# A change to a kernel

A Trainium2 kernel in raw Bass. Each change is traced through the code before it is run; then its result is given, and at the end why.

## The inputs

The reference program's inputs, by name, type and shape:

~~~text
x: float32 [6250, 256]
src: int32 [100000]
dst: int32 [100000]
edge_attr_20: float32 [100000, 20]
L0_gnn_Wf1: float32 [20, 256]
L0_gnn_bf1: float32 [256]
L0_gnn_Wf2: float32 [256, 256]
L0_gnn_bf2: float32 [256]
L0_gnn_Wu1: float32 [256, 256]
L0_gnn_bu1: float32 [256]
L0_gnn_Wu2: float32 [256, 256]
L0_gnn_bu2: float32 [256]
L0_gnn_gamma: float32 [256]
L0_gnn_beta: float32 [256]
L0_mix_Wqkv: float32 [256, 768]
L0_mix_Wproj: float32 [256, 256]
L0_mix_bproj: float32 [256]
L0_mix_ln_g: float32 [256]
L0_mix_ln_b: float32 [256]
L0_mix_Wg1: float32 [256, 64]
L0_mix_bg1: float32 [64]
L0_mix_Wg2: float32 [64, 256]
L0_mix_bg2: float32 [256]
L0_ffn_W_fx: float32 [256, 512]
L0_ffn_b_fx: float32 [512]
L0_ffn_W_x: float32 [256, 512]
L0_ffn_b_x: float32 [512]
L0_ffn_W_slice: float32 [64, 64]
L0_ffn_b_slice: float32 [64]
L0_ffn_W_q: float32 [64, 64]
L0_ffn_W_k: float32 [64, 64]
L0_ffn_W_v: float32 [64, 64]
L0_ffn_W_out: float32 [512, 256]
L0_ffn_b_out: float32 [256]
L0_ffn_temperature: float32 [1, 8, 1, 1]
~~~

## The kernel

This version passes the check below. Parts that the changes do not touch are left out, as marked.

~~~python
from contextlib import ExitStack
import concourse.bass as bass
from concourse import mybir
from concourse.alu_op_type import AluOpType as ALU
F32 = mybir.dt.float32
F32R = mybir.dt.float32r
I32 = mybir.dt.int32
ACT = mybir.ActivationFunctionType
X = mybir.AxisListType.X
ds = bass.ds
P = 128
NODES, C = 6250, 256
CB = C // P
NT = -(-NODES // P)
TAIL = NODES - (NT - 1) * P
NPAD = NT * P
GT = 7
NG = NT // GT
# ... lines 19 to 22 left out
EC = ET * P
NCH = 2 * -(-EDGES // (2 * EC))
EPAD = NCH * EC
# ... lines 26 to 31 stand in the diff
FH, FD, FG = 8, 64, 64
HG = FH * FG
HGB = HG // P
EPS = 1e-5
BIAS_ROWS = 33
XW = C + 2
def tail_cols(s, h):
    return max(0, min(HC, NODES - (NG - 1) * GC - h * HC))
def rows_of(t):
    return TAIL if isinstance(t, int) and t == NT - 1 else P
# ... lines 42 to 45 left out
class Moments:
    def __init__(self, sb, name):
        self.raw = sb(name + "_raw", [P, NT, 6], F32)
        self.mean = sb(name + "_mean", [P, NT], F32)
        self.rstd = sb(name + "_rstd", [P, NT], F32)
        self.tmp = sb(name + "_tmp", [P, 3, NT], F32)
def combine_moments(nc, dve, m, t0, n, step, base):
# ... lines 53 to 55 left out
    nc.vector.tensor_tensor(s, half(1), half(4), ALU.add).then_inc(step, 1)
    nc.vector.tensor_tensor(d, half(1), half(4), ALU.subtract).then_inc(step, 1)
    nc.vector.tensor_tensor(q, half(2), half(5), ALU.add).then_inc(step, 1)
    dve.wait_ge(step, base + 3)
    nc.vector.tensor_scalar(cut(m.mean), s, 0.5, None, ALU.mult).then_inc(step, 1)
    nc.vector.scalar_tensor_tensor(out=d, in0=d, scalar=0.25, in1=d, op0=ALU.mult,
                                   op1=ALU.mult).then_inc(step, 1)
    nc.vector.tensor_scalar(q, q, 1.0 / C, EPS, ALU.mult, ALU.add).then_inc(step, 1)
# ... lines 64 to 69 stand in the diff
    xn = sb("xn_a", [P, NT, C], F32)
    ones_f = sb("ones_f", [BIAS_ROWS, P], F32)
    x_in = [sem(f"x_in{k}") for k in range(len(parts))]
    tail_clear = sem("a_tail_clear")
    stats = sem("a_stats")
    step = sem("a_step")
# ... lines 76 to 80 left out
    zero_ready = sem("a_zero_ready")
    filled = sem("a_filled")
    ones_filled = sem("a_ones_filled")
    weights_in = sem("a_weights_in")
# ... lines 85 to 91 stand in the diff
        @block.sync
        def _(sp):
            for k, (t0, n) in enumerate(parts[:-1]):
                sp.dma_start(x[:, t0:t0 + n, :], split_rows(g.x_dram, t0, n)).then_inc(x_in[k], 16)
            sp.wait_ge(tail_clear, 1)
            sp.dma_start(x[0:TAIL, NT - 1, :], g.x_dram[(NT - 1) * P:NODES, :]).then_inc(x_in[last], 16)
            for k, (t0, n) in enumerate(parts):
# ... lines 99 to 109 stand in the diff
            nc.gpsimd.memset(g.ident[:], 0.0).then_inc(filled, 1)
            nc.gpsimd.memset(g.earlier[:], 1.0).then_inc(filled, 1)
            pool.wait_ge(filled, 2)
            nc.gpsimd.affine_select(out=g.ident[:], in_=g.ident[:], compare_op=ALU.not_equal, fill=1.0,
                                    base=0, pattern=[[-1, P]], channel_multiplier=1)
            nc.gpsimd.affine_select(out=g.earlier[:], in_=g.earlier[:], compare_op=ALU.is_gt, fill=0.0,
                                    base=0, pattern=[[-1, P]], channel_multiplier=1)
            nc.gpsimd.iota(g.trash_i[:], pattern=[[0, 1]], base=TRASH, channel_multiplier=1)
        @block.scalar
        def _(act):
            with nc.allow_non_contiguous_dma(reason="bias columns: a few hundred elements"):
                for t, src in g.weights:
                    act.dma_start(t[:], src).then_inc(weights_in, 16)
            act.wait_ge(bias_clear, len(g.biases))
# ... lines 124 to 129 stand in the diff
                nc.scalar.activation(m.rstd[:, t0:t0 + n], m.rstd[:, t0:t0 + n], ACT.Sqrt).then_inc(std_ready, 1)
            act.wait_ge(weights_in, 16 * len(g.weights))
        @block.vector
        def _(dve):
            nc.vector.memset(x[:, NT - 1, :], 0.0).then_inc(tail_clear, 1)
            for whole, _, _ in g.biases:
                nc.vector.memset(whole[:], 0.0).then_inc(bias_clear, 1)
            nc.vector.memset(ones_f[:], 1.0).then_inc(ones_filled, 1)
            dve.wait_ge(ones_filled, 1)
            nc.vector.tensor_copy(g.ones2[:], ones_f[:])
            def gather_stats(k):
                t0, n = parts[k]
                dve.wait_ge(x_in[k], 16)
                for t in range(t0, t0 + n):
                    nc.vector.bn_stats(m.raw[:, t, :], x[:, t, :]).then_inc(stats, 1)
                dve.wait_ge(stats, t0 + n)
                combine_moments(nc, dve, m, t0, n, step, MOMENT_STEPS * k)
                dve.wait_ge(step, MOMENT_STEPS * (k + 1))
                dve.sem_inc(var_ready, 1)
            def normalise(k):
                t0, n = parts[k]
                dve.wait_ge(std_ready, k + 1)
                nc.vector.reciprocal(m.rstd[:, t0:t0 + n], m.rstd[:, t0:t0 + n]).then_inc(rstd_ready, 1)
                dve.wait_ge(rstd_ready, k + 1)
                for t in range(t0, t0 + n):
                    nc.vector.tensor_scalar(xn[:, t, :], x[:, t, :], m.mean[:, t:t + 1],
                                            m.rstd[:, t:t + 1], ALU.subtract, ALU.mult).then_inc(xn_ready, 1)
            for k in range(len(parts)):
                gather_stats(k)
                if k:
                    normalise(k - 1)
            normalise(last)
            dve.wait_ge(bias_in, 32 * len(g.biases))
            for k, (whole, halves, _) in enumerate(g.biases):
                low = slice(BIAS_ROWS - 1, BIAS_ROWS)
                nc.vector.tensor_copy(halves[:], whole[:]).then_inc(halved, 1)
                dve.wait_ge(halved, k + 1)
                nc.vector.tensor_tensor(halves[low, :], whole[low, :], halves[low, :].bitcast(F32), ALU.subtract)
# ... lines 168 to 215 left out
def is_first(v):
    return isinstance(v, int) and v == 0
def pair_tiles(k):
    return range(2 * k, min(2 * k + 2, GT))
def messages_and_attention(nc, sem, sb, g):
# ... lines 221 to 253 left out
    attr_rounded = sem("e_attr_rounded")
# ... lines 255 to 267 left out
    added = [sem(f"e_added{k}") for k in range(TABLES)]
    passed = sem("e_passed")
    xn = sb("xn_stage", [P, GT, C], F32)
    res = sb("res_stage", [P, GT, C], F32)
# ... lines 272 to 284 left out
    step = sem("m_step")
# ... lines 286 to 298 left out
    def along(eng, chunk, scores=None, gram=None, context=None, output=None):
# ... lines 300 to 318 left out
    with nc.Block() as block:
        @block.sync
        def _(sp):
# ... lines 322 to 345 left out
            def store_res(s):
                sp.wait_ge(res_ready, 4 * s + 4)
                sp.dma_start(split_rows(g.res_dram, s * GT, GT), res[:]).then_inc(res_out, 16)
            def load_x(s):
                if not is_first(s):
                    sp.wait_ge(res_out, 16 * s)
                if isinstance(s, int) and s == NG - 1:
                    sp.dma_start(res[:, 0:GT - 1, :], split_rows(g.x_dram, s * GT, GT - 1)).then_inc(x_in, 16)
                    sp.dma_start(res[0:TAIL, GT - 1, :], g.x_dram[(NT - 1) * P:NODES, :]).then_inc(x_in, 16)
                else:
                    sp.dma_start(res[:], split_rows(g.x_dram, s * GT, GT)).then_inc(x_in, 16)
            def output(s, slot):
# ... lines 358 to 360 left out
                if slot == 12 and not (isinstance(s, int) and s == NG - 1):
# ... lines 362 to 372 left out
        @block.gpsimd
        def _(pool):
            def gather(i, p):
                c = 2 * i + p
                pool.wait_ge(idx_ready, c + 1)
                if not is_first(i):
                    pool.wait_ge(msg_ready, PAIRS * (c - 1))
                pool.sem_inc(passed, 1)
                for t in range(ET):
                    nc.gpsimd.indirect_dma_start(
                        gathered[p][:, t, :], None, g.xn_dram,
                        bass.IndirectOffsetOnAxis(ap=dst_idx[p][:, t:t + 1], axis=0)
                    ).then_inc(rows_in[p][t // PAIRS], 16)
                    yield
            def chunk(i, p, last, work):
                c = 2 * i + p
                ahead = None if last else gather(i + p, 1 - p)
                for t in range(ET):
                    if ahead:
                        next(ahead)
                    if t == 0:
                        pool.wait_ge(out_ready, c + 1)
# ... lines 395 to 401 stand in the diff
                        g.sums_dram[k], bass.IndirectOffsetOnAxis(ap=out_idx[p][:, t:t + 1], axis=0),
                        summed[p][:, t, :], None, compute_op=ALU.add).then_inc(added[k], 16)
# ... lines 404 to 410 stand in the diff
        @block.tensor
        def _(pe):
            T = nc.tensor
            def hidden(i, p, h):
                c = 2 * i + p
                pe.wait_ge(attr_ready, 2 * c + h + 1)
                for f in range(CB):
                    if not (is_first(c) and h == 0):
# ... lines 419 to 421 left out
            def filt(i, p, j):
# ... lines 423 to 426 left out
                if not (is_first(c) and j < 2):
# ... lines 428 to 435 left out
            def merge(i, p, j):
# ... lines 437 to 439 left out
                if not (is_first(c) and j == 0):
# ... lines 441 to 492 left out
            def gram(s, slot):
# ... lines 494 to 496 left out
                if 4 <= slot < 4 + GT:
# ... lines 498 to 500 left out
                    rows = rows_of(s * GT + t)
# ... lines 502 to 504 left out
                if 5 <= slot < 5 + GT:
# ... lines 506 to 509 left out
                    rows = rows_of(s * GT + t)
# ... lines 511 to 578 left out
        def _(act):
            A = nc.scalar
            def silu(i, p, h):
# ... lines 582 to 585 left out
                for f in range(CB):
                    A.activation(hidT[:, h, f, :], hps[f][:], ACT.Silu, bias=g.bf1[:, f:f + 1]).then_inc(hid_ready, 1)
            def copy_sums(i, p, j):
# ... lines 589 to 593 left out
                A.activation(summed[p][:, ds(2 * j, 2), :], sps[:].rearrange("p (t c) -> p t c", c=C),
                             ACT.Copy).then_inc(sum_ready, 1)
# ... lines 596 to 609 left out
            def copy_turned(dst, c0, n):
                A.activation(dst[:, :, ds(c0, n * P)].rearrange("p f (t n) -> p f t n", n=P),
                             bankT[:, 0:n * C].rearrange("p (t f n) -> p f t n", f=CB, n=P),
                             ACT.Copy).then_inc(t_free, 1)
            def scores(s, slot):
# ... lines 615 to 617 left out
                if isinstance(s, int) and s == NG - 1 and slot == 14:
                    act.wait_ge(var_ready, 1)
                    A.activation(m.rstd[:], m.rstd[:], ACT.Sqrt).then_inc(std_ready, 1)
            def gram(s, slot):
                if slot < 4:
                    h, f = slot // CB, slot % CB
                    n = tail_cols(s, h) if isinstance(s, int) and s == NG - 1 else HC
                    if is_first(s):
# ... lines 626 to 628 left out
                    A.activation(turnedT[:, f, ds(h * HC, n)], bankK[:, 0:n], ACT.Exp, bias=g.neg_k_max[:, f:f + 1],
                                 accum_out=g.k_sum[:, f, ds(2 * s + h, 1)]).then_inc(k_free, 1)
            def output(s, slot):
# ... lines 632 to 637 left out
                if 5 <= slot < 7:
                    h = slot - 5
                    act.wait_ge(k_made, k0 + h + 1)
                    A.activation(hid[:, ds(h * HC, HC)], bankK[0:GH, 0:HC], ACT.Gelu,
                                 bias=g.bg1f[:, 0:1]).then_inc(k_free, 1)
                if 7 <= slot < 11:
                    j = slot - 7
                    h, f = j // CB, j % CB
# ... lines 646 to 651 stand in the diff
            copy_sums(NCH // 2 - 1, 1, 3)
        @block.vector
        def _(dve):
            V = nc.vector
            def split_attr(i, p, h):
                c = 2 * i + p
                dve.wait_ge(attr_in[h], 48 * (c + 1))
                if not is_first(c):
                    dve.wait_ge(hid_made, 2 * (c - 1) + h + 1)
                V.tensor_copy(attr_parts[:, h, :], attr[:, h, :]).then_inc(attr_rounded, 1)
                dve.wait_ge(attr_rounded, 2 * c + h + 1)
                V.tensor_tensor(attr_parts[64:SPAN, h, :], attr[64:SPAN, h, :],
                                attr_parts[64:SPAN, h, :].bitcast(F32), ALU.subtract).then_inc(attr_ready, 1)
            def dst_columns(i, p):
                V.tensor_copy(dst_idx[p][:], dst_all[:, ds((2 * i + p) * ET, ET)]).then_inc(idx_ready, 1)
            def equal(i, p, j):
                c = 2 * i + p
                if j == 0:
                    dve.wait_ge(row_in[p], 16 * i + 16)
                    if not is_first(i):
                        dve.wait_ge(sum_made, PAIRS * (c - 1))
                for t in range(2 * j, 2 * j + 2):
# ... lines 674 to 676 left out
                    op = V.scalar_tensor_tensor(out=rank_scr[:, t, :], in0=row, scalar=col, in1=g.earlier[:],
                                                op0=ALU.is_equal, op1=ALU.mult, accum_out=rank[:, t:t + 1])
                op.then_inc(same_ready, 1)
            def out_rows(i, p):
                c = 2 * i + p
                dve.wait_ge(same_ready, PAIRS * c + PAIRS)
                V.scalar_tensor_tensor(out=redirect[:], in0=rank[:], scalar=0.0, in1=to_trash[:, ds(c * ET, ET)],
                                       op0=ALU.is_gt, op1=ALU.mult).then_inc(redirected, 1)
# ... lines 685 to 689 left out
            def message(i, p, j):
# ... lines 691 to 696 left out
                V.tensor_tensor(msg[:, j % 2, :, :], fps[j % 2][:].rearrange("p (t c) -> p t c", c=C),
                                gathered[p][:, ds(2 * j, 2), :], ALU.mult).then_inc(msg_ready, 1)
# ... lines 699 to 710 left out
            def scores(s, slot):
# ... lines 712 to 729 left out
                if slot == 10:
                    dve.wait_ge(k_made, K_FOLD + 1)
                    V.tensor_tensor(g.bg1f[:], bankK[0:GH, 0:1], g.bg1[:], ALU.add).then_inc(k_free, 1)
                    for b in range(CB):
                        V.tensor_scalar(g.wg1f[:, b, :], g.wg1[:, b, :], g.ln_g[:, b:b + 1], None,
                                        ALU.mult).then_inc(folded, 1)
# ... lines 736 to 740 left out
                if slot == 13:
                    dve.wait_ge(stats, NT)
                    combine_moments(nc, dve, m, 0, NT, step, 0)
                    dve.wait_ge(step, MOMENT_STEPS)
                    dve.sem_inc(var_ready, 1)
            def gram(s, slot):
                if is_first(s) and slot == 0:
                    dve.wait_ge(std_ready, 1)
                if 4 <= slot < 4 + GT:
                    t = slot - 4
                    rows = rows_of(s * GT + t)
                    dve.wait_ge(t_made, T_GRAM + GT * s + t + 1)
                    dve.wait_ge(gram_made, 1 + GT * s + max(t - 1, 0))
                    V.tensor_copy(e_node[0:rows, t % 2, :], bankT[0:rows, 0:C]).then_inc(node_ready, 1)
                    dve.wait_ge(node_ready, GT * s + t + 1)
                    dve.sem_inc(t_free, 1)
            def context():
                dve.wait_ge(std_ready, 1)
                V.reciprocal(m.rstd[:], m.rstd[:]).then_inc(rstd_ready, 1)
                dve.wait_ge(gram_made, 1 + NT)
# ... lines 761 to 768 left out
                for f in range(CB):
                    V.scalar_tensor_tensor(out=ctx_m[:, f, :], in0=bankK[:, ds(f * P, P)],
                                           scalar=g.k_inv[:, f:f + 1], in1=g.head_mask[:],
                                           op0=ALU.mult, op1=ALU.mult).then_inc(stage, 1)
# ... lines 773 to 777 left out
            def output(s, slot):
                t0, k0 = T_OUT + T_OUT_PER * s, K_OUT + K_OUT_PER * s
                if slot < 4:
# ... lines 781 to 784 left out
                    for n, t in enumerate(pair_tiles(slot)):
                        op = V.tensor_scalar(xhat[:, slot % 2, n, :], xn[:, t, :], m.mean[:, ds(s * GT + t, 1)],
                                             m.rstd[:, ds(s * GT + t, 1)], ALU.subtract, ALU.mult)
                    op.then_inc(xhat_ready, 1)
                if 4 <= slot < 8:
                    k = slot - 4
                    if k == 0:
                        dve.wait_ge(x_in, 16 * (s + 1) + (16 if isinstance(s, int) and s == NG - 1 else 0))
                    tiles = pair_tiles(k)
                    here = slice(tiles[0], tiles[-1] + 1)
                    V.tensor_tensor(res[:, here, :], res[:, here, :], xn[:, here, :], ALU.add).then_inc(presum_ready, 1)
                if 8 <= slot < 12:
# ... lines 797 to 801 left out
                    V.tensor_tensor(cols, bankT[:, 0:HC], cols, ALU.mult).then_inc(t_free, 1)
                if slot >= 12:
# ... lines 804 to 808 left out
                    V.tensor_tensor(res[:, here, :], bankK[:, 0:len(tiles) * C].rearrange("p (t c) -> p t c", c=C),
                                    res[:, here, :], ALU.add).then_inc(res_ready, 1)
                    dve.wait_ge(res_ready, 4 * s + k + 1)
                    dve.sem_inc(k_free, 1)
            dve.sem_inc(t_free, 1)
# ... lines 814 to 826 stand in the diff
            V.tensor_tensor(wf1_parts[32:64, :], wf1_raw[32:64, :], wf1_parts[32:64, :].bitcast(F32),
                            ALU.subtract).then_inc(wf1_ready, 1)
            split_attr(0, 0, 0)
# ... lines 830 to 834 left out
def update_nodes(nc, sem, sb, g):
    w = g.w
    wx_t = sb("wx_t", [FD, FH, C], F32)
    w_slice = sb("w_slice", [FD, FG], F32)
    b_x = sb("b_x", [FD, FH], F32)
    b_slice = sb("b_slice", [1, FG], F32)
    temp = sb("temp", [P, FH], F32)
    inv_temp = sb("inv_temp", [P, FH], F32)
# ... lines 843 to 848 stand in the diff
    step = sem("u_step")
    root = sem("u_root")
# ... lines 851 to 857 left out
    turned = sem("u_turned")
# ... lines 859 to 868 left out
    part = [[sb(f"part{p}{k}", [P, GT, C], F32) for k in range(TABLES)] for p in range(2)]
# ... lines 870 to 882 left out
    heads = lambda ap: ap.rearrange("p (h n) -> p h n", h=FH)
    wide = lambda ap, n: ap.unsqueeze(2).to_broadcast([n, FH, FG])
    with nc.Block() as block:
        @block.sync
        def _(sp):
            for s in range(NG):
                if s >= 2:
                    sp.wait_ge(turned, 4 * (s - 1))
                for k in range(TABLES):
                    sp.dma_start(part[s % 2][k][:], split_rows(g.sums_dram[k], s * GT, GT)).then_inc(parts_in[s % 2], 16)
            sp.dma_start(g.res[:], split_rows(g.res_dram, 0, NT)).then_inc(res_in, 16)
        @block.tensor
        def _(pe):
            pe.wait_ge(weights_in, 16 * len(weights))
            for s in range(NG):
                pe.wait_ge(agg_ready, s + 1)
                for k in range(4):
# ... lines 900 to 905 left out
                    mm.then_inc(turned, 1)
# ... lines 907 to 942 left out
        def _(act):
# ... lines 944 to 953 left out
            for s in range(NG):
                for k in range(4):
                    n = 2 if k < 3 else 1
                    act.wait_ge(turned, 4 * s + k + 1)
                    if s:
                        act.wait_ge(hid_made, 4 * s)
                    nc.scalar.activation(
                        aggT[:, :, ds(k * 2 * P, n * P)].rearrange("p f (t n) -> p f t n", n=P),
                        turn[k % 2][:, 0:n * C].rearrange("p (t f n) -> p f t n", f=CB, n=P),
                        ACT.Copy).then_inc(turn_copied, 1)
# ... lines 964 to 978 left out
            act.wait_ge(step, MOMENT_STEPS)
            nc.scalar.activation(m.rstd[:], m.rstd[:], ACT.Sqrt).then_inc(root, 1)
        @block.vector
        def _(dve):
            def fold_slices():
                dve.wait_ge(fold, 5)
                dve.wait_ge(folded, 1)
                nc.vector.tensor_tensor(heads(bias[:]), heads(g.ps[2][0:1, :]),
                                        b_slice[:].unsqueeze(1).to_broadcast([1, FH, FG]), ALU.add).then_inc(fold, 1)
                dve.wait_ge(fold, 6)
# ... lines 989 to 995 stand in the diff
                nc.vector.tensor_copy(g.logit_bias[:], spread[:]).then_inc(fold, 1)
                dve.wait_ge(fold, 9)
                low = slice(BIAS_ROWS - 1, BIAS_ROWS)
                nc.vector.tensor_tensor(g.logit_bias[low, :], spread[low, :], g.logit_bias[low, :].bitcast(F32),
                                        ALU.subtract)
# ... lines 1001 to 1012 left out
            nc.vector.reciprocal(inv_temp[:], temp[:]).then_inc(fold, 1)
# ... lines 1014 to 1035 left out
            nc.vector.tensor_tensor(scale[:], g.gamma[:], sd[:], ALU.mult).then_inc(chain, 1)
            dve.wait_ge(chain, 6)
            nc.vector.tensor_tensor(shift[:], mv[:, :, 0], scale[:], ALU.mult).then_inc(chain, 1)
            dve.wait_ge(chain, 7)
            nc.vector.tensor_tensor(shift[:], g.beta[:], shift[:], ALU.subtract).then_inc(chain, 1)
            dve.wait_ge(res_in, 16)
            for s in range(NG):
                for k in range(4):
                    n = 2 if k < 3 else 1
                    dve.wait_ge(back_made, 4 * s + k + 1)
                    here = g.res[:, ds(s * GT + 2 * k, n), :]
# ... lines 1047 to 1049 left out
                    for t in range(s * GT + 2 * k, s * GT + 2 * k + n):
                        nc.vector.bn_stats(m.raw[:, t, :], g.res[:, t, :]).then_inc(row_stats, 1)
            dve.wait_ge(row_stats, NT)
            combine_moments(nc, dve, m, 0, NT, step, 0)
            dve.wait_ge(root, 1)
# ... lines 1055 to 1063 stand in the diff
    exp_ready = sem("h_exp_ready")
    sum_ready = sem("h_sum_ready")
    inv_ready = sem("h_inv_ready")
    w_ready = sem("h_w_ready")
# ... lines 1068 to 1076 stand in the diff
    tps = g.ps[0]
    lps = [g.ps[1], g.ps[2]]
    wps = g.ps[3]
# ... lines 1080 to 1087 stand in the diff
        whole = (NT - 2) // RING
        with eng.Fori(1, whole) as i:
            for r in range(RING):
                step(RING * i + r, r)
        for t in range(RING * whole, NT):
            step(t, t % RING)
    with nc.Block() as block:
        @block.tensor
        def _(pe):
# ... lines 1097 to 1177 stand in the diff
                dve.wait_ge(exp_ready, t + 1)
                V.tensor_reduce(tot[r % 2][:], heads(ex[r][:]), X, ALU.add).then_inc(sum_ready, 1)
                dve.wait_ge(sum_ready, t + 1)
                V.reciprocal(tot[r % 2][:], tot[r % 2][:]).then_inc(inv_ready, 1)
# ... lines 1182 to 1197 stand in the diff
    w = g.w
    w_fx = sb("w_fx", [P, CB, FH * FD], F32)
    b_fx = sb("b_fx", [1, FH * FD], F32)
    w_q = sb("w_q", [FD, FD], F32)
    w_k = sb("w_k", [FD, FD], F32)
    w_v = sb("w_v", [FD, FD], F32)
    w_out = sb("w_out", [FD, FH, C], F32)
    norm = sb("norm", [P, HGB, 2], F32)
    tok = sb("tok", [P, HGB, XW], F32)
    tokT = sb("tokT", [P, CB, HG], F32)
    share = sb("share", [1, HG], F32)
    fxT = sb("fxT", [FD, HG], F32)
    qT = sb("qT", [FD, HG], F32)
    kT = sb("kT", [FD, HG], F32)
    v = sb("v", [FG, FH * FD], F32)
    at = sb("at", [FG, HG], F32)
# ... lines 1214 to 1220 stand in the diff
    expo = sem("i_exp")
    acc = g.ps[4:8]
    heads = lambda ap: ap.rearrange("p (h n) -> p h n", h=FH)
    wide = lambda ap: ap.unsqueeze(2).to_broadcast([FG, FH, FG])
    with nc.Block() as block:
        @block.sync
        def _(sp):
            for t, src in ((w_fx, w["ffn_W_fx"].rearrange("(b p) n -> p b n", p=P)),
                           (b_fx, w["ffn_b_fx"].rearrange("(a n) -> a n", a=1)),
                           (w_q, w["ffn_W_q"]), (w_k, w["ffn_W_k"]), (w_v, w["ffn_W_v"]),
                           (w_out, w["ffn_W_out"].rearrange("(h d) n -> d h n", h=FH))):
                sp.dma_start(t[:], src).then_inc(loaded, 16)
        @block.vector
        def _(dve):
            V = nc.vector
            for q in range(HGB):
                V.tensor_scalar(norm[:, q, 0:1], acc[q][:, C:C + 1], EPS, None, ALU.add).then_inc(vec, 1)
            dve.wait_ge(vec, 4)
            V.reciprocal(norm[:, :, 1], norm[:, :, 0]).then_inc(vec, 1)
            dve.wait_ge(vec, 5)
            for q in range(HGB):
                V.tensor_scalar(tok[:, q, :], acc[q][:, 0:XW], norm[:, q, 1:2], None, ALU.mult).then_inc(vec, 1)
            dve.wait_ge(mat, 1)
            for b in range(CB):
                V.tensor_copy(tokT[:, b, :], g.ps[b][:]).then_inc(vec, 1)
            V.tensor_copy(share[:], g.ps[2][0:1, :]).then_inc(vec, 1)
            dve.wait_ge(mat, 2)
            V.tensor_copy(fxT[:], g.ps[3][0:FD, :]).then_inc(vec, 1)
            dve.wait_ge(mat, 3)
            V.tensor_copy(qT[:], g.ps[4][0:FD, :]).then_inc(vec, 1)
            V.tensor_copy(kT[:], g.ps[5][0:FD, :]).then_inc(vec, 1)
            V.tensor_copy(v[:], g.ps[6][0:FG, :]).then_inc(vec, 1)
            dve.wait_ge(mat, 4)
            V.tensor_reduce(neg[:], heads(g.ps[7][0:FG, :]), X, ALU.max, negate=True).then_inc(vec, 1)
            dve.wait_ge(vec, 17)
            V.tensor_tensor(heads(at[:]), heads(g.ps[7][0:FG, :]), wide(neg[:]), ALU.add).then_inc(vec, 1)
            dve.wait_ge(expo, 1)
            V.tensor_reduce(tot[:], heads(at[:]), X, ALU.add).then_inc(vec, 1)
            dve.wait_ge(vec, 19)
            V.reciprocal(tot[:], tot[:]).then_inc(vec, 1)
            dve.wait_ge(vec, 20)
            V.tensor_tensor(heads(at[:]), heads(at[:]), wide(tot[:]), ALU.mult).then_inc(vec, 1)
            dve.wait_ge(mat, 5)
            V.tensor_copy(atT[:], g.ps[0][0:FG, :]).then_inc(vec, 1)
            dve.wait_ge(mat, 6)
            V.tensor_copy(oT[:], g.ps[1][0:FD, :]).then_inc(vec, 1)
            dve.wait_ge(mat, 7)
            for q in range(HGB):
                V.tensor_copy(g.m_out[:, q, :], g.ps[2 + q][:, 0:C])
        @block.scalar
        def _(act):
            act.wait_ge(vec, 18)
            nc.scalar.activation(at[:], at[:], ACT.Exp, scale=float(FD) ** -0.5).then_inc(expo, 1)
        @block.tensor
        def _(pe):
# ... lines 1276 to 1315 left out
def slice_output(nc, sem, sb, g):
# ... lines 1317 to 1321 left out
    with nc.Block() as block:
        @block.tensor
        def _(pe):
            for u in range(NT):
                if u % 2 == 0 and u >= 8:
                    pe.wait_ge(ready, u // 2 - 3)
                out = yps[u // 2 % 4][:, ds(u % 2 * C, C)]
                nc.tensor.matmul(out, g.ones2[:], g.b_out[:], start=True, stop=False)
                for q in range(HGB):
                    mm = nc.tensor.matmul(out, g.wT[:, q, ds(u * P, P)], g.m_out[:, q, :], start=False, stop=q == HGB - 1)
                if u % 2 or u == NT - 1:
                    mm.then_inc(made, 1)
        @block.vector
        def _(dve):
            for k in range(-(-NT // 2)):
                n = min(2, NT - 2 * k)
                dve.wait_ge(made, k + 1)
                here = g.res[:, ds(2 * k, n), :]
                nc.vector.tensor_tensor(here, yps[k % 4][:, 0:n * C].rearrange("p (t c) -> p t c", c=C), here,
                                        ALU.add).then_inc(ready, 1)
        @block.sync
        def _(sp):
            done = 0
            whole = NT - 1
            for t0 in range(0, whole, 8):
                sp.wait_ge(ready, t0 // 2 + 4)
                sp.dma_start(split_rows(g.out_dram, t0, 8), g.res[:, t0:t0 + 8, :]).then_inc(stored[0], 16)
                done += 16
            sp.wait_ge(ready, -(-NT // 2))
            sp.dma_start(g.out_dram[whole * P:NODES, :], g.res[0:TAIL, whole, :]).then_inc(stored[1], 16)
            sp.wait_ge(stored[0], done)
            sp.wait_ge(stored[1], 16)
def gps_layer(nc, w, x, attr_T, src_rows, src_cols, dst_cols, out):
    with ExitStack() as ctx:
        def sem(name):
            return ctx.enter_context(nc.semaphore(name))
        def sb(name, shape, dt):
            return ctx.enter_context(nc.sbuf_tensor(name, shape, dt))
# ... lines 1360 to 1367 left out
        g.sums_dram = [nc.dram_tensor(f"sums{k}", [ROWS, C], F32).ap() for k in range(TABLES)]
        g.ps = [ctx.enter_context(nc.psum_tensor(f"bank{b}", [P, 512], F32)) for b in range(8)]
# ... lines 1370 to 1374 left out
        g.biases = []
        g.bf2, g.bproj, g.b_out = (bias_row(sb, g, name) for name in ("gnn_bf2", "mix_bproj", "ffn_b_out"))
# ... lines 1377 to 1385 stand in the diff
            g.neg_k_max = sb_mix("neg_k_max", [P, CB], F32)
            g.k_sum = sb_mix("k_sum", [P, CB, 2 * NG], F32)
            g.k_tot = sb_mix("k_tot", [P, CB], F32)
            g.k_inv = sb_mix("k_inv", [P, CB], F32)
            g.bg1f = sb_mix("bg1f", [GH, 1], F32)
            g.wg1f = sb_mix("wg1f", [P, CB, GH], F32)
            g.head_mask = sb_mix("head_mask", [P, P], F32)
# ... lines 1393 to 1399 stand in the diff
            sb_late = lambda *a: late.enter_context(nc.sbuf_tensor(*a))
            g.m_out = sb_late("m_out", [P, HGB, C], F32)
            g.wT = sb_late("wT", [P, HGB, NPAD], F32)
# ... lines 1403 to 1405 left out
def kernel(**inputs):
# ... lines 1407 to 1410 left out
    attr_T = np.zeros((EF, EPAD), np.float32)
# ... lines 1412 to 1414 left out
    dst = np.zeros((EPAD,), np.int32)
# ... lines 1416 to 1423 left out
    weights["ffn_W_xT"] = np.ascontiguousarray(weights.pop("ffn_W_x").reshape(C, FH, FD).transpose(2, 1, 0))
    nc = bacc.Bacc("TRN2", target_bir_lowering=False, num_devices=1)
    declare = lambda name, v: nc.dram_tensor(name, v.shape, mybir.dt.from_np(v.dtype), kind="ExternalInput").ap()
# ... lines 1427 to 1433 left out
~~~

## The check

Each version is built for the chip and then run in the instruction-level simulator with its race detector on. The run must end, and the outputs must be finite and agree with the reference within bounds. A version can fail by a data race, a semaphore race, a deadlock, NaN or inf, wrong values, a read of memory that it has not written, or a refusal by the build. The simulator fills memory that was never written with NaN and refuses most reads of bytes that still belong to an earlier tile.

## Change 1, to the kernel above

~~~diff
--- before.py
+++ after.py
@@ -26,6 +26,7 @@
 TRASH = NODES
 PAD_SRC = NODES + P
 ROWS = -(-(PAD_SRC + 1) // P) * P
+CLEARS = 8
 TABLES = 2
 MH, MD = 8, 32
 GH = C // 4
@@ -64,6 +65,11 @@
     dve.wait_ge(step, base + 6)
     nc.vector.tensor_tensor(cut(m.rstd), q, d, ALU.add).then_inc(step, 1)
 MOMENT_STEPS = 7
+def clear_table(eng, g, k):
+    flat = g.sums_dram[k].rearrange("(p r) c -> p (r c)", p=P)
+    width = g.zeros.shape[1]
+    for n in range(CLEARS):
+        eng.dma_start(flat[:, n * width:(n + 1) * width], g.zeros[:]).then_inc(g.table_clear[k], 16)
 def first_layernorm(nc, sem, sb, g):
     parts = [(12 * k, 12) for k in range(4)] + [(NT - 1, 1)]
     x = sb("x_rows_a", [P, NT, C], F32)
@@ -85,7 +91,6 @@
     bias_clear = sem("a_bias_clear")
     bias_in = sem("a_bias_in")
     halved = sem("a_halved")
-    width = g.zeros.shape[1]
     m = g.mom
     last = len(parts) - 1
     with nc.Block() as block:
@@ -99,11 +104,6 @@
                 sp.wait_ge(xn_ready, t0 + n)
                 sp.dma_start(split_rows(g.xn_dram, t0, n), xn[:, t0:t0 + n, :]).then_inc(xn_out, 16)
             sp.wait_ge(xn_out, 16 * len(parts))
-            sp.wait_ge(zero_ready, 1)
-            for table in g.sums_dram:
-                flat = table.rearrange("(p r) c -> p (r c)", p=P)
-                for k in range(ROWS // P * C // width):
-                    sp.dma_start(flat[:, k * width:(k + 1) * width], g.zeros[:]).then_inc(g.tables_clear, 16)
         @block.gpsimd
         def _(pool):
             nc.gpsimd.memset(g.zeros[:], 0.0).then_inc(zero_ready, 1)
@@ -124,6 +124,8 @@
             for whole, _, row in g.biases:
                 for k in (0, BIAS_ROWS - 1):
                     act.dma_start(whole[k:k + 1, :], row).then_inc(bias_in, 16)
+            act.wait_ge(zero_ready, 1)
+            clear_table(act, g, 0)
             for k in range(len(parts)):
                 t0, n = parts[k]
                 act.wait_ge(var_ready, k + 1)
@@ -395,7 +397,9 @@
                     if t % 2 == 0:
                         pool.wait_ge(sum_ready, PAIRS * c + t // 2 + 1)
                     k = t % TABLES
-                    if not (is_first(c) and t < TABLES):
+                    if is_first(c) and t < TABLES:
+                        pool.wait_ge(g.table_clear[k], 16 * CLEARS)
+                    else:
                         pool.wait_ge(added[k], 16 * (PER * c + t // TABLES))
                     pool.sem_inc(passed, 1)
                     nc.gpsimd.indirect_dma_start(
@@ -404,7 +408,6 @@
             nc.gpsimd.memset(attr[:], 0.0).then_inc(cleared, 1)
             for _g in gather(0, 0):
                 pass
-            pool.wait_ge(g.tables_clear, g.clear_count)
             along(pool, chunk)
             for k in range(TABLES):
                 pool.wait_ge(added[k], 16 * PER * NCH)
@@ -646,6 +649,9 @@
                     act.wait_ge(k_made, k0 + 2 + j + 1)
                     A.activation(gate[:, f, ds(h * HC, HC)], bankK[:, 0:HC], ACT.Sigmoid,
                                  bias=g.bg2[:, f:f + 1]).then_inc(k_free, 1)
+            act.wait_ge(attr_rounded, 1)
+            for k in range(1, TABLES):
+                clear_table(act, g, k)
             silu(0, 0, 0)
             silu(0, 0, 1)
             along(act, chunk, scores, gram, None, output)
@@ -814,13 +820,13 @@
             dve.sem_inc(k_free, 1)
             V.memset(wf1_raw[:], 0.0).then_inc(cleared, 1)
             dve.wait_ge(cols_in, 32)
+            dst_columns(0, 0)
+            dst_columns(0, 1)
             V.tensor_copy(src_f[:], src_i).then_inc(cols_ready, 1)
             V.tensor_copy(trash_f[:], g.trash_i[:]).then_inc(cols_ready, 1)
             dve.wait_ge(cols_ready, 2)
             V.tensor_scalar(to_trash[:], src_f[:], trash_f[:, 0:1], -1.0, ALU.subtract, ALU.mult).then_inc(cols_ready, 1)
             dve.wait_ge(cols_ready, 3)
-            dst_columns(0, 0)
-            dst_columns(0, 1)
             dve.wait_ge(wf1_in, 48)
             V.tensor_copy(wf1_parts[:], wf1_raw[:]).then_inc(wf1_ready, 1)
             dve.wait_ge(wf1_ready, 1)
@@ -843,6 +849,8 @@
     bias = sb("slice_bias", [1, HG], F32)
     spread = sb("slice_bias_rows", [BIAS_ROWS, HG], F32)
     ends = sb("slice_bias_ends", [1, BIAS_ROWS], F32)
+    w_logit = sb("w_logit", [P, CB, HG], F32)
+    logit_w = sem("u_logit_w")
     fold = sem("u_fold")
     folded = sem("u_folded")
     row_stats = sem("u_row_stats")
@@ -989,7 +997,12 @@
                 nc.vector.tensor_tensor(heads(bias[:]), heads(bias[:]), wide(inv_temp[0:1, :], 1),
                                         ALU.mult).then_inc(fold, 1)
                 for b in range(CB):
-                    nc.vector.tensor_tensor(heads(g.w_logit[:, b, :]), heads(g.ps[b][:]), wide(inv_temp[:], P), ALU.mult)
+                    nc.vector.tensor_tensor(heads(w_logit[:, b, :]), heads(g.ps[b][:]), wide(inv_temp[:], P),
+                                            ALU.mult).then_inc(logit_w, 1)
+                dve.wait_ge(logit_w, CB)
+                nc.vector.tensor_copy(g.logit_high[:], w_logit[:]).then_inc(logit_w, 1)
+                dve.wait_ge(logit_w, CB + 1)
+                nc.vector.tensor_tensor(g.logit_low[:], w_logit[:], g.logit_high[:].bitcast(F32), ALU.subtract)
                 dve.wait_ge(folded, 2)
                 nc.vector.tensor_copy(spread[:], g.ps[3][0:BIAS_ROWS, :]).then_inc(fold, 1)
                 dve.wait_ge(fold, 8)
@@ -1055,9 +1068,11 @@
             nc.vector.reciprocal(m.rstd[:], m.rstd[:])
 def slice_tokens(nc, sem, sb, g):
     RING = 4
+    LAG = 2
     x2_ready = sem("h_x2_ready")
     turned = sem("h_turned")
-    x2T_ready = sem("h_x2T_ready")
+    xT_high = sem("h_xT_high")
+    xT_low = sem("h_xT_low")
     logit_made = sem("h_logit_made")
     max_ready = sem("h_max_ready")
     shifted = sem("h_shifted")
@@ -1068,9 +1083,17 @@
     w_turned = sem("h_w_turned")
     wT_ready = sem("h_wT_ready")
     tok_made = sem("h_tok_made")
+    x_high, x_low = sem("h_x_high"), sem("h_x_low")
+    w_high, w_low = sem("h_w_high"), sem("h_w_low")
+    ones_ready = sem("h_ones_ready")
     x2 = [sb(f"x2_{p}", [P, XW], F32) for p in range(RING)]
-    x2T = [sb(f"x2T_{p}", [P, CB, P], F32) for p in range(2)]
+    x2h = [sb(f"x2h_{p}", [P, XW], F32R) for p in range(2)]
+    x2l = [sb(f"x2l_{p}", [P, XW], F32R) for p in range(2)]
+    xTh = [sb(f"xTh_{p}", [P, CB, P], F32R) for p in range(2)]
+    xTl = [sb(f"xTl_{p}", [P, CB, P], F32R) for p in range(2)]
     ex = [sb(f"ex_{p}", [P, HG], F32) for p in range(RING)]
+    wh = [sb(f"wh_{p}", [P, HG], F32R) for p in range(2)]
+    wl = [sb(f"wl_{p}", [P, HG], F32R) for p in range(2)]
     neg_max = [sb(f"neg_max{p}", [P, FH], F32) for p in range(2)]
     tot = [sb(f"tot{p}", [P, FH], F32) for p in range(2)]
     m = g.mom
@@ -1080,8 +1103,11 @@
     acc = g.ps[4:8]
     heads = lambda ap: ap.rearrange("p (h n) -> p h n", h=FH)
     wide = lambda ap: ap.unsqueeze(2).to_broadcast([P, FH, FG])
+    blocks = lambda ap: ap.rearrange("p (b n) -> p b n", b=CB)
     def is_known(t, bound):
         return isinstance(t, int) and t < bound
+    def exists(t):
+        return not (isinstance(t, int) and t >= NT)
     def over_tiles(eng, step):
         for t in range(RING):
             step(t, t)
@@ -1097,81 +1123,126 @@
             def turn_x(t, r):
                 pe.wait_ge(x2_ready, t + 1)
                 if not is_known(t, 1):
-                    pe.wait_ge(x2T_ready, t)
+                    pe.wait_ge(xT_low, t)
                 for b in range(CB):
                     mm = nc.tensor.transpose(tps[:, ds(b * P, P)], x2[r][:, ds(b * P, P)], g.ident[:])
                 mm.then_inc(turned, 1)
             def logits(t, r):
                 bank = lps[r % 2][:]
-                pe.wait_ge(x2T_ready, t + 1)
+                pe.wait_ge(xT_low, t + 1)
                 if not is_known(t, 2):
                     pe.wait_ge(shifted, t - 1)
                 nc.tensor.matmul(bank, g.ones2[:], g.logit_bias[:], start=True, stop=False)
                 for b in range(CB):
-                    mm = nc.tensor.matmul(bank, x2T[r % 2][:, b, :], g.w_logit[:, b, :], start=False, stop=b == CB - 1)
+                    for x, y in ((xTh, g.logit_high), (xTh, g.logit_low), (xTl, g.logit_high)):
+                        mm = nc.tensor.matmul(bank, x[r % 2][:, b, :], y[:, b, :], start=False,
+                                              stop=b == CB - 1 and x is xTl)
                 mm.then_inc(logit_made, 1)
-            def use(t, r):
+            def turn_w(t, r):
                 pe.wait_ge(w_ready, t + 1)
                 if not is_known(t, 1):
                     pe.wait_ge(wT_ready, t)
                 for q in range(HGB):
                     mm = nc.tensor.transpose(wps[:, ds(q * P, P)], ex[r][:, ds(q * P, P)], g.ident[:])
                 mm.then_inc(w_turned, 1)
+            def tokens(t, r):
                 rows = rows_of(t)
-                for q in range(HGB):
-                    mm = nc.tensor.matmul(acc[q][:, 0:XW], ex[r][0:rows, ds(q * P, P)], x2[r][0:rows, :],
-                                          start=is_known(t, 1), stop=isinstance(t, int) and t == NT - 1)
+                pe.wait_ge(x_low, t + 1)
+                pe.wait_ge(w_high, t + 1)
+                for x, y in ((wh, x2h), (wh, x2l), (wl, x2h)):
+                    if x is wl:
+                        pe.wait_ge(w_low, t + 1)
+                    for q in range(HGB):
+                        mm = nc.tensor.matmul(acc[q][:, 0:XW], x[r % 2][0:rows, ds(q * P, P)], y[r % 2][0:rows, :],
+                                              start=is_known(t, 1) and x is wh and y is x2h,
+                                              stop=isinstance(t, int) and t == NT - 1 and x is wl)
                 mm.then_inc(tok_made, 1)
             def step(t, r):
-                if not (isinstance(t, int) and t == NT - 1):
+                logits(t, r)
+                if not is_known(t, LAG):
+                    turn_w(t - LAG, (r - LAG) % RING)
+                if exists(t + 1):
                     turn_x(t + 1, (r + 1) % RING)
-                logits(t, r)
-                if not is_known(t, 2):
-                    use(t - 2, (r - 2) % RING)
+                if not is_known(t, LAG):
+                    tokens(t - LAG, (r - LAG) % RING)
             turn_x(0, 0)
             over_tiles(pe, step)
-            for t in (NT - 2, NT - 1):
-                use(t, t % RING)
+            for t in range(NT - LAG, NT):
+                turn_w(t, t % RING)
+                tokens(t, t % RING)
         @block.scalar
         def _(act):
-            def copy_x(t, r):
+            A = nc.scalar
+            def copy_xT(t, r):
                 act.wait_ge(turned, t + 1)
                 if not is_known(t, 2):
                     act.wait_ge(logit_made, t - 1)
-                nc.scalar.activation(x2T[r % 2][:], tps[:, 0:C].rearrange("p (b n) -> p b n", b=CB),
-                                     ACT.Copy).then_inc(x2T_ready, 1)
+                    act.wait_ge(xT_low, t - 1)
+                A.activation(xTh[r % 2][:], blocks(tps[:, 0:C]), ACT.Copy).then_inc(xT_high, 1)
             def expo(t, r):
                 act.wait_ge(shifted, t + 1)
-                nc.scalar.activation(ex[r][:], ex[r][:], ACT.Exp).then_inc(exp_ready, 1)
+                A.activation(ex[r][:], ex[r][:], ACT.Exp).then_inc(exp_ready, 1)
             def copy_w(t):
                 act.wait_ge(w_turned, t + 1)
-                nc.scalar.activation(g.wT[:, :, ds(t * P, P)], wps[:].rearrange("p (q n) -> p q n", q=HGB),
-                                     ACT.Copy).then_inc(wT_ready, 1)
+                A.activation(g.wT[:, :, ds(t * P, P)], wps[:].rearrange("p (q n) -> p q n", q=HGB),
+                             ACT.Copy).then_inc(wT_ready, 1)
+            def round_both(t, r):
+                act.wait_ge(x2_ready, t + 1)
+                if not is_known(t, 2):
+                    act.wait_ge(tok_made, t - 1)
+                A.activation(x2h[r % 2][:], x2[r][:], ACT.Copy).then_inc(x_high, 1)
+                act.wait_ge(w_ready, t + 1)
+                A.activation(wh[r % 2][:], ex[r][:], ACT.Copy).then_inc(w_high, 1)
             def step(t, r):
-                if not (isinstance(t, int) and t == NT - 1):
-                    copy_x(t + 1, (r + 1) % RING)
+                if not is_known(t, LAG):
+                    copy_w(t - LAG)
+                if exists(t + 1):
+                    copy_xT(t + 1, (r + 1) % RING)
+                expo(t, r)
+                if not is_known(t, 1):
+                    round_both(t - 1, (r - 1) % RING)
+            copy_xT(0, 0)
+            over_tiles(act, step)
+            round_both(NT - 1, (NT - 1) % RING)
+            for t in range(NT - LAG, NT):
+                copy_w(t)
+        @block.gpsimd
+        def _(pool):
+            G = nc.gpsimd
+            def low_halves(t, r):
+                pool.wait_ge(x_high, t + 1)
                 if not is_known(t, 2):
-                    copy_w(t - 2)
-                expo(t, r)
-            copy_x(0, 0)
-            over_tiles(act, step)
-            for t in (NT - 2, NT - 1):
-                copy_w(t)
+                    pool.wait_ge(tok_made, t - 1)
+                G.tensor_tensor(x2l[r % 2][:], x2[r][:], x2h[r % 2][:].bitcast(F32), ALU.subtract).then_inc(x_low, 1)
+                pool.wait_ge(w_high, t + 1)
+                G.tensor_tensor(wl[r % 2][:], ex[r][:], wh[r % 2][:].bitcast(F32), ALU.subtract).then_inc(w_low, 1)
+            def step(t, r):
+                if not is_known(t, 1):
+                    low_halves(t - 1, (r - 1) % RING)
+            over_tiles(pool, step)
+            low_halves(NT - 1, (NT - 1) % RING)
         @block.vector
         def _(dve):
             V = nc.vector
             def normalise(t, r):
                 if not is_known(t, RING):
-                    dve.wait_ge(tok_made, t - RING + 1)
-                V.tensor_scalar(x2[r][:, 0:C], g.res[:, t, :],
-                                m.mean[:, ds(t, 1)], m.rstd[:, ds(t, 1)],
+                    dve.wait_ge(turned, t - RING + 1)
+                    dve.wait_ge(x_low, t - RING + 1)
+                V.tensor_scalar(x2[r][:, 0:C], g.res[:, t, :], m.mean[:, ds(t, 1)], m.rstd[:, ds(t, 1)],
                                 ALU.subtract, ALU.mult).then_inc(x2_ready, 1)
+            def low_xT(t, r):
+                dve.wait_ge(xT_high, t + 1)
+                if not is_known(t, 2):
+                    dve.wait_ge(logit_made, t - 1)
+                V.tensor_tensor(xTl[r % 2][:], blocks(tps[:, 0:C]), xTh[r % 2][:].bitcast(F32),
+                                ALU.subtract).then_inc(xT_low, 1)
             def shift(t, r):
                 dve.wait_ge(logit_made, t + 1)
                 V.tensor_reduce(neg_max[r % 2][:], heads(lps[r % 2][:]), X, ALU.max, negate=True).then_inc(max_ready, 1)
                 dve.wait_ge(max_ready, t + 1)
                 if not is_known(t, RING):
-                    dve.wait_ge(tok_made, t - RING + 1)
+                    dve.wait_ge(w_low, t - RING + 1)
+                    dve.wait_ge(w_turned, t - RING + 1)
                 V.tensor_tensor(heads(ex[r][:]), heads(lps[r % 2][:]), wide(neg_max[r % 2][:]),
                                 ALU.add).then_inc(shifted, 1)
             def divide(t, r):
@@ -1182,16 +1253,20 @@
                 dve.wait_ge(inv_ready, t + 1)
                 V.tensor_tensor(heads(ex[r][:]), heads(ex[r][:]), wide(tot[r % 2][:]), ALU.mult).then_inc(w_ready, 1)
             def step(t, r):
+                if exists(t + 2):
+                    normalise(t + 2, (r + 2) % RING)
                 shift(t, r)
+                if exists(t + 1):
+                    low_xT(t + 1, (r + 1) % RING)
                 if not is_known(t, 1):
                     divide(t - 1, (r - 1) % RING)
-                if not (isinstance(t, int) and t >= NT - 2):
-                    normalise(t + 2, (r + 2) % RING)
             for r in range(RING):
-                V.memset(x2[r][:, C:C + 1], 1.0)
-                V.memset(x2[r][:, C + 1:XW], 0.0)
+                V.memset(x2[r][:, C:C + 1], 1.0).then_inc(ones_ready, 1)
+                V.memset(x2[r][:, C + 1:XW], 0.0).then_inc(ones_ready, 1)
+            dve.wait_ge(ones_ready, 2 * RING)
             normalise(0, 0)
             normalise(1, 1)
+            low_xT(0, 0)
             over_tiles(dve, step)
             divide(NT - 1, (NT - 1) % RING)
 def slice_attention(nc, sem, sb, g):
@@ -1214,7 +1289,7 @@
     atT = sb("atT", [FG, HG], F32)
     neg = sb("neg", [FG, FH], F32)
     tot = sb("a_tot", [FG, FH], F32)
-    oT = sb("oT", [FD, HG], F32)
+    oT = qT
     loaded = sem("i_loaded")
     vec = sem("i_vec")
     mat = sem("i_mat")
@@ -1377,9 +1452,8 @@
         with ExitStack() as mixing:
             sb_mix = lambda *a: mixing.enter_context(nc.sbuf_tensor(*a))
             g.weights = mixing_weights(sb_mix, g)
-            g.zeros = sb_mix("zeros", [P, 1600], F32)
-            g.tables_clear = sem("tables_clear")
-            g.clear_count = 16 * TABLES * (ROWS // P * C // g.zeros.shape[1])
+            g.zeros = sb_mix("zeros", [P, ROWS // P * C // CLEARS], F32)
+            g.table_clear = [sem(f"table_clear{k}") for k in range(TABLES)]
             scoped(first_layernorm, g)
             g.xT = sb_mix("xT", [P, CB, NPAD], F32)
             g.k_max = sb_mix("k_max", [P, CB, 2 * NG], F32)
@@ -1393,7 +1467,8 @@
             g.wqm = sb_mix("wqm", [P, CB, C], F32)
             scoped(messages_and_attention, g)
         g.res = sb("res", [P, NT, C], F32)
-        g.w_logit = sb("w_logit", [P, CB, HG], F32)
+        g.logit_high = sb("logit_high", [P, CB, HG], F32R)
+        g.logit_low = sb("logit_low", [P, CB, HG], F32R)
         g.logit_bias = sb("logit_bias", [BIAS_ROWS, HG], F32R)
         scoped(update_nodes, g)
         with ExitStack() as late:
~~~

### Trace

1. Hunks in order.
- Adds `CLEARS = 8` and `clear_table(eng, g, k)`: eight DMAs from `g.zeros` into `sums_dram[k]`, counted on `g.table_clear[k]`.
- `first_layernorm` loses `width` and the SP clearing loop. ACT now waits `zero_ready` and clears table 0.
- Pool waits for `table_clear[k]` before the first scatter into each table. The `tables_clear` wait goes.
- ACT clears table 1 in `messages_and_attention` after `attr_rounded` reaches 1.
- `dst_columns(0, 0)` and `(0, 1)` move ahead of the `src_f` copies.
- `update_nodes` gets a local `w_logit`, the semaphore `logit_w`, and writes `g.logit_high` and `g.logit_low`.
- `slice_tokens` splits x, xT and the weights into F32R halves, adds a Pool stream, and reorders PE, ACT and DVE.
- `oT = qT` in `slice_attention`; `g.zeros`, `g.table_clear` and the logit tensors are declared anew.

2. Clear sizes. ROWS = ceil(6379/128)*128 = 6400, so a partition holds 50*256 = 12800 floats. `ROWS // P * C // CLEARS` is 1600, and eight slices cover 12800. Each semaphore ends at 8*16 = 128, and Pool waits `16 * CLEARS` = 128. Only the full sum satisfies that wait, so several DMAs sharing one semaphore leave no ambiguous value.

3. Is every scatter behind its clear? At c = 0, t = 0 and t = 1 wait on `table_clear[0]` and `table_clear[1]`. At t = 2 the else arm waits `added[0]` at 16*(0+1), as before. Later scatters sit on the same Pool stream after those waits. `zeros` is ordered for ACT by its `zero_ready` wait. It lives in `mixing`, which closes after Pool has seen both clears. Closed.

4. Can `act.wait_ge(attr_rounded, 1)` hang? Its producer is DVE `split_attr(0, 0, 0)`, which waits `attr_in[0]` at 48 and skips `hid_made` for c = 0. The printed DVE waits ahead of it are `cols_in`, `wf1_in` and `wf1_ready`; none needs ACT. Pool clears `attr` before its gather. No printed edge returns to ACT.

5. The moved `dst_columns`. It still follows `dve.wait_ge(cols_in, 32)`, so `dst_all` is loaded. `idx_ready` now rises before `src_i` is read, so Pool may begin filling `gathered[0]` earlier. Does `src_i`, used without `[:]`, view a buffer that the gather writes? Its declaration is left out, so this stays unproved. No printed line makes an overlap.

6. Logit weights. Two `tensor_tensor` writes bring `logit_w` to 2 and DVE waits CB = 2. The copy makes 3, and DVE waits 3 before subtracting `logit_high`. Each same-engine read-after-write has the semaphore that the Trainium skill's VectorE page requires. The last write of `logit_low` is read only in a later Block, as the old `w_logit` was.

7. Operand legality. Pool's instructions touch `x2`, `x2h`, `x2l`, `ex`, `wh` and `wl`, all SBUF. `low_xT` has one PSUM input, `tps`, and one SBUF input. Every new DVE operand starts at partition 0. Both matmul sides are F32R. XW = 258 and 512 columns of fp32 fit a bank.

8. x buffers, middle tile t = 10. `normalise(10)` rewrites `x2[2]` of tile 6 and waits `turned` 7 and `x_low` 7. PE's transpose and Pool's subtraction are done, and the latter waited `x_high` 7, so ACT's read is done too. PE tokens now read `x2h` and `x2l` only. `round_both(10)` rewrites `x2h[0]` and waits `tok_made` 9, covering tile 8. PE had waited `x_low` 9 before it, so Pool's read of `x2h` is also covered. `x2l` is written after the same wait. The columns C and C+1 are set under `ones_ready` = 8 before the first `x2_ready`.

9. Transposed x. `copy_xT(10)` waits `logit_made` 9 and `xT_low` 9, freeing `xTh[0]` from PE and DVE. `low_xT` waits `xT_high` 11 before reading `tps`, so ACT and DVE never read that bank together. PE's next write, `turn_x(11)`, waits `xT_low` 11, which follows both reads. Closed.

10. Weight buffers. `shift(10)` rewrites `ex[2]` after `w_low` 7 and `w_turned` 7. Pool reached `w_low` after `w_high`, so ACT's reading is covered. `wh` and `wl` are protected by `tok_made` 9, since PE waits `w_low` before its last four matmuls. `logits(10)` waits `shifted` 9 for its bank; `turn_w` waits `wT_ready` for `wps`.

11. Accumulation. In `tokens(0)`, `start` is true only for `wh` with `x2h`, once in each of four banks. All later products add. The final stop is at t = 48 with `wl`. In logits the bias matmul starts, and stop falls at b = 1 with `xTl`. The three products drop only low*low. Tile 48 uses 106 rows in `tokens`.

12. Deadlock, steady state. PE step t needs `xT_low` t+1 and `w_ready` t-1, both from DVE step t-1. DVE step t-1 needs `logit_made` t, `xT_high` t+1 and `exp_ready` t-1. The first follows PE `logits(t-1)`. The second follows PE `turn_x(t)`, issued in step t-1 after `turn_w(t-3)`, whose `w_ready` t-2 is from DVE step t-2. PE `tokens(t-2)` needs `w_low` t-1 from Pool step t-1, fed by ACT `round_both(t-2)`, which needs `tok_made` t-3 from PE step t-2. No cycle forms.

13. Ends. Start: `turn_x(0)`, `copy_xT(0)`, `low_xT(0)`, then `logits(0)`. The loop covers t = 4 to 43 with i = 1 to 10 and static steps run from 4*11 = 44 to 48 if the upper bound 11 is exclusive, matching the unchanged `over_tiles`. Finish: ACT `round_both(48)` needs `tok_made` 47, from `tokens(46)` in PE step 48. `copy_w(47)` then releases `turn_w(48)`. Pool's `low_halves(48)` also needs only `tok_made` 47. It ends.

14. `oT = qT`. DVE writes `oT` after `mat` 6. The matmuls are left out, but the order of `mat` shows scores at `mat` 4, the apparent last use of `qT`. Shape and dtype agree.

15. Space in `slice_attention`, bytes per partition. `res` 50176, logits 8192, `logit_bias` 2048, `m_out` 4096 and `wT` 100352 give 164864. Local tensors without a separate `oT` give 37760. Moments are 2156, `ident`, `earlier` and `ones2` about 1536, the three bias pairs about 6144: 212460. The Trainium skill gives about 208 KiB = 212992 usable. Some persistent shapes are left out, so the margin of about 500 is an estimate; a second 2048-byte `oT` would exceed it. `slice_tokens` has 28864 local and totals 203564.

16. Weighing. No fault follows from the printed lines. Remaining risks are the tight space and the hidden storage of `src_i`. The riskiest new access is Pool's reading of `wh` and `ex` beside ACT and DVE rewrites. It is closed by `dve.wait_ge(w_low, t - RING + 1)` and by PE waiting `w_low` before `tok_made`. The forecast is a pass.

Verdict before the run: it passes the check (chance of passing: 77 in 100).

### Result

The version passed the check.

## Why change 1 passed

A near version was refused by the build:

~~~text
AssertionError: ran out of SBUF while allocating tensor oT (dt.float32[64, 512]); need 2048B, have 256B (base=229088, top=229344)
  line 1479, in gps_layer: scoped(slice_attention, g)
  line 1437, in scoped: stage(nc, sem, lambda *a: inner.enter_context(nc.sbuf_tensor(*a)), *args)
  line 1292, in slice_attention: oT = sb("oT", [FD, HG], F32)
  line 1437, in <lambda>: stage(nc, sem, lambda *a: inner.enter_context(nc.sbuf_tensor(*a)), *args)
~~~

From that version to this one (the hunks that bear on the fault; 5 others are left out):

~~~diff
--- before.py
+++ after.py
@@ -1290,5 +1290,5 @@
     neg = sb("neg", [FG, FH], F32)
     tot = sb("a_tot", [FG, FH], F32)
-    oT = sb("oT", [FD, HG], F32)
+    oT = qT
     loaded = sem("i_loaded")
     vec = sem("i_vec")
~~~

The tightest place is SBUF in `slice_attention`. The change replaces the lasting 4096-byte `g.w_logit` with `g.logit_high` and `g.logit_low`, 4096 bytes per partition each, and both are still allocated there beside `g.wT` and `g.res`. The line that keeps the build legal is `oT = qT`.

The near version kept `oT = sb("oT", [FD, HG], F32)`. The message gives base=229088 and top=229344, so 256 bytes remained for a 2048-byte tensor, 1792 too few. No other allocation differs between the two versions, and `oT` was the last one, so this version ends 256 bytes under the top. The move of `normalise` between engines takes no space. The near version was refused at build, so its Pool `normalise` was not run.

The rule, that a tensor must fit between base and top, comes from the message.

Sharing the bytes is sound if the last read of `qT` precedes the write of `oT`. DVE writes `oT` only after `dve.wait_ge(mat, 6)`, while the scores in `g.ps[7]` are complete at `mat` 4. The matmuls are left out; the run with the race detector reported no conflict.

In the stream, `dve.wait_ge(w_low, t - RING + 1)` holds back the rewrite of `ex`, and PE's own wait on `w_low` before `tok_made` holds back the rewrite of `wh`, until Pool has read them. The run supports that order in the simulator.

On a chip. No chip run of this version is shown, and a pass in the simulator leaves that open.

The trace in hindsight. The forecast was right. Step 15 decided it: its statement that "a second 2048-byte `oT` would exceed it" matches the refusal, while its sum of 212460 bytes was an estimate and came out somewhat low.

Step 15's "margin of about 500" is false: the message leaves 256. Step 4's "The printed DVE waits ahead of it are `cols_in`, `wf1_in` and `wf1_ready`" omits `cols_ready`, waited at 2 and 3; DVE itself raises it, so the conclusion stands. Step 13's "also needs only `tok_made` 47" is false: `low_halves(48)` also waits `x_high` 49 and `w_high` 49.

Steps 5 and 14 rested on left-out lines, the storage of `src_i` and the readers of `qT`. The pass settles both for the simulator only.

To carry over. When a change enlarges tensors that outlive a stage, add up every later stage that still holds them, and for a name reused to save space check that the last read of the old contents is ordered before the first new write.
